# A change to a kernel

A Trainium2 kernel in raw Bass. Each change is traced through the code before it is run; then its result is given, and at the end why.

## The inputs

From the reference program:

~~~python
kernel_name = 'mk_flamingo_gated_d1_seqx_r4_eba8a0'
~~~

The reference program's inputs, by name, type and shape:

~~~text
x: float32 [2, 1024, 256]
ctx_1024: float32 [2, 77, 256]
g_xattn: float32 [1]
g_ffn: float32 [1]
L0_xattn_Wq: float32 [256, 256]
L0_xattn_bq: float32 [256]
L0_xattn_Wk: float32 [256, 256]
L0_xattn_bk: float32 [256]
L0_xattn_Wv: float32 [256, 256]
L0_xattn_bv: float32 [256]
L0_xattn_Wo: float32 [256, 256]
L0_xattn_bo: float32 [256]
L0_ffn_router_w: float32 [256, 8]
L0_ffn_w_in: float32 [8, 256, 256]
L0_ffn_b_in: float32 [8, 256]
L0_ffn_w_out: float32 [8, 256, 256]
L0_ffn_b_out: float32 [8, 256]
~~~

## The kernel

This version passes the check below. Parts that the changes do not touch are left out, as marked.

~~~python
from contextlib import ExitStack
import numpy as np
import concourse.bass as bass
from concourse import mybir
F32 = mybir.dt.float32
F32R = mybir.dt.float32r
F16 = mybir.dt.float16
I32 = mybir.dt.int32
U32 = mybir.dt.uint32
ALU = mybir.AluOpType
ACT = mybir.ActivationFunctionType
AX_X = mybir.AxisListType.X
P = 128
BATCH, SEQ, D = 2, 1024, 256
KV, NH, DH = 77, 16, 16
E, TOPK = 8, 2
TOK = BATCH * SEQ
TILES = TOK // P
BLK = 4
BLOCKS = TILES // BLK
BN = BLK * P
HH = NH // 2
HALF = HH * KV
CH = 5
XP = 3
REST = 2 * KV - P
PAD = 32 - REST
HT = TILES // BATCH
STAGES = [(0, 8), (8, 12), (12, 16)]
SIZE = [t1 - t0 for t0, t1 in STAGES]
GROUP = [0, 0, 1]
GT = [12, 4]
PAIRS = [GT[n] * P * TOPK for n in range(2)]
NT = [(PAIRS[n] - E) // P + E for n in range(2)]
JB = NT[0]
ALL = NT[0] + NT[1]
Q = TOPK * HT
SEGS = 3 * E
PACK = 8
WORDS = [-(-NT[n] // PACK) for n in range(2)]
LIST = WORDS[0] * PACK
XRING = 14
W = D + 1
XL = 8
HOLD = 15
REP = 12
YU = 5
YZ = 3
YC_AT = JB + 9
COMBINE_AT = JB + 7
YRING = 16
EPS = 1e-5
AFTER = {
# ... lines 54 to 92 left out
def empty_slots():
    t = np.zeros((NT[0] * P, W), np.float32)
    t[:, D] = PAIRS[0] + np.arange(NT[0] * P)
    return t
def build(nc, a, place):
    ctx = ExitStack()
    with ctx:
        early, late = ExitStack(), ExitStack()
        def sb(name, shape, dt, st=ctx):
            return st.enter_context(nc.sbuf_tensor(name, shape, dt))
        def sem(name):
            return ctx.enter_context(nc.semaphore(name))
# ... lines 105 to 117 left out
        zT_lo = sb("zT_lo", [P, 2, BN], F32R)
        c_sb = sb("c_sb", [P, 2, BN], F32)
        cT_hi = sb("cT_hi", [P, 2, BN], F32R)
        cT_lo = sb("cT_lo", [P, 2, BN], F32R)
# ... lines 122 to 157 left out
        def setup_view(n):
            at[0] += n
            return prob[:, at[0] - n:at[0]]
# ... lines 161 to 170 left out
        def mo(name, shape, dt):
            return sb(name, shape, dt, late)
# ... lines 173 to 215 left out
        def pair(name, n=2):
            return ctx.enter_context(nc.psum_tensor(name, [P, n, 512], F32))
        pG = pair("pG")
        pM = pair("pM")
        pA = pair("pA", 4)
        pS, pV = pA[:, 0:2, :], pA[:, 2:4, :]
        pL = [pG, pG, pM, pG]
        pR = [pG, pS, pG]
        slots = [nc.dram_tensor(f"slots{n}", [NT[n] * P, W], F32, kind="Internal").ap() for n in range(2)]
        y_rows = [nc.dram_tensor(f"y_rows{n}", [PAIRS[0] + NT[n] * P, D], F32, kind="Internal").ap()
                  for n in range(2)]
        s_x = [sem(f"s_x{b}") for b in range(BLOCKS)]
        s_ctx, s_wk, s_wv, s_cst, s_sel = sem("s_ctx"), sem("s_wk"), sem("s_wv"), sem("s_cst"), sem("s_sel")
        s_wq, s_wo, s_bias, s_brow, s_rw = sem("s_wq"), sem("s_wo"), sem("s_bias"), sem("s_brow"), sem("s_rw")
        s_stage = [sem("s_stage0"), sem("s_stage1")]
        s_bst = [sem("s_bst0"), sem("s_bst1")]
        s_fill = [sem(f"s_fill{n}") for n in range(BATCH)]
        s_first = [[sem(f"s_first{s}{h}") for h in range(2)] for s in range(len(STAGES))]
        s_second = [sem(f"s_second{s}") for s in range(len(STAGES))]
        pos_ready, row_ready, dst_ready = sem("pos_ready"), sem("row_ready"), sem("dst_ready")
        s_xl = [sem(f"s_xl{r}") for r in range(XL)]
        s_ys = [sem(f"s_ys{r}") for r in range(YRING)]
        s_yc = [sem(f"s_yc{t}") for t in range(GT[0] // 2)]
        s_out = sem("s_out")
        s_last, last_ready = [sem(f"s_last{t}") for t in range(GT[1])], sem("last_ready")
        dve_step, pool_step, act_step = sem("dve_step"), sem("pool_step"), sem("act_step")
        rep_ready, wq_h, wo_h, tg_ready = sem("rep_ready"), sem("wq_h"), sem("wo_h"), sem("tg_ready")
        wq_ready, wo_ready = sem("wq_ready"), sem("wo_ready")
        k_ps, kt_ready, v_ps, v_raw, v_ready, warm_ready = sem("k_ps"), sem("kt_ready"), sem("v_ps"), sem("v_raw"), sem("v_ready"), sem("warm_ready")
        kh_ready, kl_ready, k1_ready, ones_ready = sem("kh_ready"), sem("kl_ready"), sem("k1_ready"), sem("ones_ready")
        bo_ps, ob_ready, cst_ready, m_zero = sem("bo_ps"), sem("ob_ready"), sem("cst_ready"), sem("m_zero")
        bst_zero, bst_used, btab_ready, stage_used = sem("bst_zero"), sem("bst_used"), sem("btab_ready"), sem("stage_used")
        var1, var2, rstd1, rstd2 = sem("var1"), sem("var2"), sem("rstd1"), sem("rstd2")
        z_ready, zT_ps, z_hi, z_lo = sem("z_ready"), sem("zT_ps"), sem("z_hi"), sem("z_lo")
        q_ps, q_hi, q_lo = sem("q_ps"), sem("q_hi"), sem("q_lo")
        sm_ps, sm_red, mT_ps, m_ready = sem("sm_ps"), sem("sm_red"), sem("mT_ps"), sem("m_ready")
        s_ps, exp_done, pv_ps, normed = sem("s_ps"), sem("exp_done"), sem("pv_ps"), sem("normed")
        den_ps, c_hi, c_lo, o_ps = sem("den_ps"), sem("c_hi"), sem("c_lo"), sem("o_ps")
        x1_ready, z2_ready, z2T_ps, z2T_ready = sem("x1_ready"), sem("z2_ready"), sem("z2T_ps"), sem("z2T_ready")
        lg_ps, lg_ready = sem("lg_ps"), sem("lg_ready")
        dif_ready, e_ready, m_done, rank_ps = sem("dif_ready"), sem("e_ready"), sem("m_done"), sem("rank_ps")
        rank_taken = sem("rank_taken")
        ex_ready = sem("ex_ready")
        xT_ps, x_hi, x_lo = sem("xT_ps"), sem("x_hi"), sem("x_lo")
        h_ps, h_ready, hT_ps, h_hi, h_lo = sem("h_ps"), sem("h_ready"), sem("hT_ps"), sem("h_hi"), sem("h_lo")
        y_ps, y_ready, combined, out_ready = sem("y_ps"), sem("y_ready"), sem("combined"), sem("out_ready")
        def c(name):
            lo, hi = place[name]
            return cst[:, lo:hi]
        ident = c("ident")
        x_t = a["x"].rearrange("(b t p) d -> b p t d", p=P, t=BLK)
        out_t = a["out"].rearrange("(b t p) d -> b p t d", p=P, t=2)
        y_t = y_rows[0][0:PAIRS[0], :].rearrange("(k b t p) d -> k b p t d", p=P, t=2, k=TOPK)
        z2 = [z[:].rearrange("p (t w) -> p t w", w=W) for z in (z2a, z2b)]
        brow = z2a[0:1, 5 * W:5 * W + D]
        def y_of(k, u):
            if u == YU:
                return z2a[:, k * 2 * D:(k + 1) * 2 * D].rearrange("p (t d) -> p t d", t=2)
            if u >= YZ:
                return (cT_hi, cT_lo)[k][:, u - YZ, :].bitcast(F32).rearrange("p (t d) -> p t d", t=2)
            return yc[k][:, 2 * u:2 * u + 2, :]
        out_last = a["out"][GT[0] * P:TOK, :].rearrange("(t p) d -> t p d", p=P)
        def last_y(k, t):
            return yc[k][:, t, :]
        def z2_rows(b):
            return z2[b // 2][:, b % 2 * BLK:(b % 2 + 1) * BLK, 0:D]
        def xs(b):
            return x_sb[:, b * BLK:(b + 1) * BLK, :]
        def pz(b):
            return pG if b <= 1 else pM
        def m_slot(b, h):
            return (b + 1) % 2 if b else h
        def maxima(b, h):
            return b + 2 if b else h + 1
        def unit(blk, half):
            return (2 * blk + half) % 3
# ... lines 292 to 294 left out
            def two(w):
                return w.rearrange("(k p) n -> p k n", p=P)
# ... lines 297 to 329 left out
            def rows_sent(s):
                for h in range(2):
                    sp.wait_ge(s_first[s][h], 16 * (SIZE[s] // 2))
                sp.wait_ge(s_second[s], 16 * SIZE[s])
# ... lines 334 to 348 left out
            def outputs_there(n):
                for r in range(YRING):
                    sp.wait_ge(s_ys[r], 16 * len(range(r, (JB, ALL)[n], YRING)))
            def load_last(t):
                sp.dma_start(last_y(0, t), y_rows[1][t * P:(t + 1) * P, :]).then_inc(s_last[t], 16)
            def load_outputs(at):
                for k in range(TOPK):
                    sp.dma_start(y_of(k, at), y_t[k, at]).then_inc(s_yc[at], 16)
            def store(u):
                sp.wait_ge(out_ready, u + 1)
                sp.dma_start(out_t[u], x_sb[:, 2 * u:2 * u + 2, :]).then_inc(s_out, 16)
# ... lines 360 to 376 left out
        def _(pool):
            step = [0]
            def link(ins):
                step[0] += 1
                ins.then_inc(pool_step, 1)
                pool.wait_ge(pool_step, step[0])
            def inv_std(which, n, src, done):
                pool.wait_ge(src, n + 1)
                if which or n >= 3:
                    pool.wait_ge((z_ready, z2_ready)[which], n)
                link(nc.gpsimd.tensor_scalar(veps[:, which, :], mv[:, which, :, 1], EPS, None, ALU.add))
                link(nc.gpsimd.tensor_tensor(rstd[:, which, :], veps[:, which, :], half[:], ALU.pow))
                nc.gpsimd.tensor_tensor(nb[:, which, :], nm[:, which, :], rstd[:, which, :],
                                        ALU.mult).then_inc(done, 1)
            def split_weights(u0, u1):
                for u in range(u0, u1):
                    e, which = u // 2, u % 2
                    sl = slice(e * 2 * D, (e + 1) * 2 * D)
                    pool.wait_ge(s_stage[u % 2], 16 * (u // 2 + 1))
                    link(nc.gpsimd.tensor_copy(w_hi[which][:, sl], stage[:, u % 2, :]))
                    nc.gpsimd.tensor_tensor(w_lo[which][:, sl], stage[:, u % 2, :],
                                            w_hi[which][:, sl].bitcast(F32),
                                            ALU.subtract).then_inc(stage_used, 1)
# ... lines 400 to 403 left out
            def key_blocks(b, part, dst, done):
                for h in range(2):
                    nc.gpsimd.tensor_tensor(
                        dst[b][:, h, :].rearrange("p (h n) -> p h n", n=KV),
                        part[:, h, b * KV:(b + 1) * KV].unsqueeze(1).broadcast_to([P, HH, KV]),
                        c("mask_k").unsqueeze(2).broadcast_to([P, HH, KV]), ALU.mult).then_inc(done, 1)
            def key_columns(b, part, dst, done):
                for s, n, at in ((0, KV, 0), (1, P - KV, KV)):
                    nc.gpsimd.tensor_tensor(
                        dst[b][:, :, at:at + n], part[:, :, b * KV:b * KV + n],
                        c("parity")[:, s:s + 1].unsqueeze(1).broadcast_to([P, 2, n]), ALU.mult).then_inc(done, 1)
                for h in range(2):
                    nc.gpsimd.tensor_tensor(
                        dst[b][:, h, P:2 * P].rearrange("p (r c) -> p r c", c=32),
                        part[:, h, (b + 1) * KV - 32:(b + 1) * KV].unsqueeze(1).broadcast_to([P, 4, 32]),
                        c("mask_kr").rearrange("p (r c) -> p r c", c=32), ALU.mult).then_inc(done, 1)
            inv_std(0, 0, var1, rstd1)
            pool.wait_ge(wq_h, 1)
# ... lines 422 to 428 left out
            def value_block(n):
                b, part = n // 2, n % 2
                pool.wait_ge(v_raw, n + 1)
                size = (32, P)[part]
                parts = "p (a c) -> p a c"
                nc.gpsimd.tensor_tensor(
                    vb[:, b, part, :].rearrange(parts, c=size), vraw[:, n, :].rearrange(parts, c=size),
                    c(("mask_vm", "mask_vr")[part]).unsqueeze(1).broadcast_to([P, D // size, size]),
                    ALU.mult).then_inc(v_ready, 1)
            value_block(0)
            value_block(1)
# ... lines 440 to 461 left out
            def number_rows(s, k, h):
                t0, n = STAGES[s][0] % HT, SIZE[s] // 2
                pool.wait_ge(z2_ready, s + 2)
                if k:
                    pool.wait_ge(s_first[s][h], 16 * n)
                row = k * GT[GROUP[s]] + (0, 8, 0)[s] + h * n
                nc.gpsimd.tensor_copy(z2[int(s > 0)][:, t0 + h * n:t0 + (h + 1) * n, D:W],
                                      c("out_row")[:, row:row + n].unsqueeze(2)).then_inc(row_ready, 1)
            def send(s, k, t):
                q, h = k * SIZE[s] + t, 2 * t // SIZE[s]
                if q == 0:
                    pool.wait_ge(pos_ready, s + 1)
                    pool.wait_ge(s_fill[GROUP[s]], 16)
                if t % (SIZE[s] // 2) == 0:
                    pool.wait_ge(row_ready, 4 * s + 2 * k + h + 1)
                pool.indirect_dma_start(
                    out=slots[GROUP[s]], out_offset=bass.IndirectOffsetOnAxis(ap=pos_u[:, s, q:q + 1], axis=0),
                    in_=z2[int(s > 0)][:, STAGES[s][0] % HT + t, :], in_offset=None,
                ).then_inc(s_second[s] if k else s_first[s][h], 16)
            def scatter(j):
                pool.wait_ge(y_ready, j + 1)
                pool.wait_ge(dst_ready, j + 1)
                pool.indirect_dma_start(
                    out=y_rows[int(j >= JB)], out_offset=bass.IndirectOffsetOnAxis(ap=dst_i[:, j:j + 1], axis=0),
                    in_=y_sb[:, j % YRING, :], in_offset=None,
                ).then_inc(s_ys[j % YRING], 16)
            def send_stage(s):
                n = SIZE[s] // 2
                number_rows(s, 0, 0)
                number_rows(s, 0, 1)
                for t in range(SIZE[s]):
                    send(s, 0, t)
                    if s == 0 and t == 4:
                        inv_std(1, 2, var2, rstd2)
                for h in range(2):
                    number_rows(s, 1, h)
                    for t in range(h * n, (h + 1) * n):
                        send(s, 1, t)
# ... lines 500 to 506 left out
            for i in range(TOPK * SIZE[2]):
                k, t = i // SIZE[2], i % SIZE[2]
                if k and t % 2 == 0:
                    number_rows(2, 1, t // 2)
                send(2, k, t)
# ... lines 512 to 515 left out
        def _(act):
            act.wait_ge(s_ctx, 16)
            ctx4 = ctxT.rearrange("p k (b n) -> p k b n", b=BATCH)
            for k in range(2):
                nc.scalar.activation(ctx_rep[:, k, :, 0:KV], ctx4[:, k, :, :], ACT.Copy)
                nc.scalar.activation(ctx_rep[:, k, :, KV:P], ctx4[:, k, :, 0:P - KV], ACT.Copy)
                for b in range(BATCH):
                    last = nc.scalar.activation(ctx_rep[:, k, b, P:2 * P].rearrange("p (r c) -> p r c", c=32),
                                                ctx4[:, k, b, KV - 32:KV].unsqueeze(1).broadcast_to([P, 4, 32]),
                                                ACT.Copy)
            last.then_inc(rep_ready, 1)
            act.wait_ge(s_wq, 16)
            nc.scalar.activation(wq_hi[:].rearrange("p k n -> p (k n)"), stage[:, 0, :], ACT.Copy).then_inc(wq_h, 1)
            def split_z(b):
                act.wait_ge(zT_ps, 2 * b + 2)
                if b >= 1:
                    act.wait_ge(q_ps, 2 * b)
                for k in range(2):
                    nc.scalar.activation(zT_hi[:, k, :], pz(b)[:, k, :], ACT.Copy).then_inc(z_hi, 1)
            def split_q(b, h):
                act.wait_ge(q_ps, 2 * b + h + 1)
                if 2 * b + h >= 3:
                    act.wait_ge(s_ps, XP * (2 * b + h - 2))
                nc.scalar.activation(qT_hi[:, unit(b, h), :], pG[:, h, :], ACT.Identity,
                                     bias=bcol[:, h:h + 1]).then_inc(q_hi, 1)
            def negate_max(b, h):
                act.wait_ge(mT_ps, maxima(b, h))
                src = pG if b == 0 and h == 0 else pM
                nc.scalar.activation(m_sb[:, m_slot(b, h), :], src[:, 0, :], ACT.Copy,
                                     scale=-1.0).then_inc(m_ready, 1)
            def exp(b, s):
                h, t = s // XP, s % XP
                act.wait_ge(s_ps, 2 * XP * b + s + 1)
                if b >= 1 and t == 0:
                    act.wait_ge(pv_ps, 2 * (b - 1) + h + 1)
                at = (h * CH + 2 * t) * BN
                n = 1 if t == 2 else 2
                banks = pA[:, 2 * t % 4:2 * t % 4 + n, :]
                nc.scalar.activation(prob[:, at:at + n * BN].rearrange("p (a n) -> p a n", n=BN), banks,
                                     ACT.Exp).then_inc(exp_done, 1)
            def split_c(b):
                act.wait_ge(normed, 2 * (b + 1))
                if b >= 1:
                    act.wait_ge(o_ps, b)
                nc.scalar.activation(cT_hi[:], c_sb[:], ACT.Copy).then_inc(c_hi, 1)
            def copy_z2(b):
                act.wait_ge(z2T_ps, b + 1)
                if b >= 1:
                    act.wait_ge(lg_ps, b)
                nc.scalar.activation(z2T[:], pL[b][:], ACT.Copy).then_inc(z2T_ready, 1)
            def scaled(which, src, dst, done):
                for i in range(BLK):
                    last = nc.scalar.activation(dst[:, i, :], src[:, i, :], ACT.Identity, bias=nb[:, which, i:i + 1],
                                                scale=rstd[:, which, i:i + 1])
                last.then_inc(done, 1)
            def norm1(b):
                act.wait_ge(rstd1, b + 1)
                act.wait_ge(zT_ps, 2 * b)
                scaled(0, xs(b), z_sb, z_ready)
            def norm2(b):
                act.wait_ge(rstd2, b + 1)
                if b == 0:
                    act.wait_ge(bst_used, 2)
                    act.wait_ge(ob_ready, 1)
                elif b == 2:
                    act.wait_ge(q_ps, 2 * BLOCKS)
                    act.wait_ge(zT_ps, 2 * BLOCKS)
                    act.wait_ge(s_ps, XP * BLOCKS)
                scaled(1, xs(b), z2_rows(b), z2_ready)
            def router_exp(n):
                act.wait_ge(dif_ready, n + 1)
                t0 = n * GT[0]
                g = gd[:, t0:t0 + GT[n], :]
                nc.scalar.activation(g, g, ACT.Exp).then_inc(e_ready, 1)
            def take_v(n):
                act.wait_ge(v_ps, n + 1)
                nc.scalar.activation(vraw[:, n, :], pV[:, n % 2, 0:D], ACT.Copy).then_inc(v_raw, 1)
            act.wait_ge(s_bias, 16)
            split_z(0)
            take_v(0)
            take_v(1)
            split_q(0, 0)
            split_q(0, 1)
            act.wait_ge(s_sel, 16)
            nc.scalar.activation(sel[:].rearrange("p h n -> p (h n)"), sel_f, ACT.Copy).then_inc(cst_ready, 1)
            take_v(2)
            take_v(3)
            negate_max(0, 0)
            nc.scalar.activation(tri16[:, 0, :], c("tri"), ACT.Copy)
            nc.scalar.activation(ones_a[:], c("ones_a"), ACT.Copy)
            nc.scalar.activation(ones_b[:], c("ones_b"), ACT.Copy).then_inc(ones_ready, 1)
            act.wait_ge(s_wo, 16)
            nc.scalar.activation(wo_hi[:].rearrange("p k n -> p (k n)"), stage[:, 1, :], ACT.Copy).then_inc(wo_h, 1)
            act.wait_ge(s_brow, 32)
            nc.scalar.activation(tg[:], gates_in[:], ACT.Tanh).then_inc(tg_ready, 1)
            act.wait_ge(v_ps, 4)
            act.wait_ge(cst_ready, 1)
            for b in range(3):
                if b:
                    split_c(b - 1)
                exp(b, 0)
                exp(b, 1)
                split_z(b + 1)
                exp(b, 2)
                if b < 2:
                    act.dma_start(slots[b], a["empty"][0:NT[b] * P, :]).then_inc(s_fill[b], 16)
                if b == 0:
                    negate_max(0, 1)
                split_q(b + 1, 0)
                if b:
                    norm2(b - 1)
                else:
                    act.wait_ge(v_ready, 4)
                exp(b, 3)
                split_q(b + 1, 1)
                if b == 0:
                    act.wait_ge(k1_ready, 10)
                exp(b, 4)
                exp(b, 5)
                if b:
                    copy_z2(b - 1)
                if b < 2:
                    norm1(b + 2)
                negate_max(b + 1, 1)
            split_c(2)
            for s in range(3):
                exp(3, s)
            for s in range(3, 6):
                exp(3, s)
            norm2(2)
            split_c(3)
            copy_z2(2)
            def x_high(j):
                act.wait_ge(xT_ps, j + 1)
                if j >= 2:
                    act.wait_ge(h_ps, j - 1)
                nc.scalar.activation(xT_hi[:, j % 2, :], pS[:, 0, 0:D], ACT.Copy).then_inc(x_hi, 1)
            def gelu(j):
                act.wait_ge(h_ps, j + 1)
                if j >= 2:
                    act.wait_ge(hT_ps, j - 1)
                nc.scalar.activation(h_sb[:, j % 2, :], pM[:, j % 2, 0:D],
                                     ACT.Gelu_apprx_tanh).then_inc(h_ready, 1)
            def h_high(j):
                act.wait_ge(hT_ps, j + 1)
                if j >= 2:
                    act.wait_ge(y_ps, j - 1)
                nc.scalar.activation(hT_hi[:, j % 2, :], pS[:, 1, 0:D], ACT.Copy).then_inc(h_hi, 1)
            def take_y(j):
                act.wait_ge(y_ps, j + 1)
                if j >= YRING:
                    act.wait_ge(s_ys[j % YRING], 16 * (j // YRING))
                nc.scalar.activation(y_sb[:, j % YRING, :], pV[:, j % 2, 0:D], ACT.Copy).then_inc(y_ready, 1)
            def last_norm(i):
                if i == 0:
                    act.wait_ge(rstd2, BLOCKS)
                ins = nc.scalar.activation(z2_rows(3)[:, i, :], xs(3)[:, i, :], ACT.Identity,
                                           bias=nb[:, 1, i:i + 1], scale=rstd[:, 1, i:i + 1])
                if i == BLK - 1:
                    ins.then_inc(z2_ready, 1)
# ... lines 676 to 701 left out
        def _(dve):
            step = [0]
            def link(ins):
                step[0] += 1
                ins.then_inc(dve_step, 1)
                dve.wait_ge(dve_step, step[0])
            def stats(which, src, done):
                for i in range(BLK):
                    last = nc.vector.bn_stats(st6[:, which, i, :], src[:, i, :])
                link(last)
                for i in range(BLK):
                    last = nc.vector.bn_aggr(mv[:, which, i, :], st6[:, which, i, :])
                link(last)
                nc.vector.tensor_scalar(nm[:, which, :], mv[:, which, :, 0], -1.0, None, ALU.mult).then_inc(done, 1)
            def stats1(b):
                dve.wait_ge(s_x[b], 16)
                if b >= 1:
                    dve.wait_ge(rstd1, b)
                stats(0, xs(b), var1)
            def norm1(b):
                dve.wait_ge(rstd1, b + 1)
                if b >= 1:
                    dve.wait_ge(zT_ps, 2 * b)
                for i in range(BLK):
                    last = nc.vector.tensor_scalar(z_sb[:, i, :], xs(b)[:, i, :], mv[:, 0, i, 0:1],
                                                   rstd[:, 0, i:i + 1], ALU.subtract, ALU.mult)
                last.then_inc(z_ready, 1)
            def split_z(b):
                for k in range(2):
                    dve.wait_ge(z_hi, 2 * b + k + 1)
                    nc.vector.tensor_tensor(zT_lo[:, k, :], pz(b)[:, k, :], zT_hi[:, k, :].bitcast(F32),
                                            ALU.subtract).then_inc(z_lo, 1)
            def split_q(b, h):
                dve.wait_ge(q_hi, 2 * b + h + 1)
                u = unit(b, h)
                nc.vector.scalar_tensor_tensor(out=qT_lo[:, u, :], in0=pG[:, h, :], scalar=bcol[:, h:h + 1],
                                               in1=qT_hi[:, u, :].bitcast(F32), op0=ALU.add,
                                               op1=ALU.subtract).then_inc(q_lo, 1)
            def reduce_max(b, h, i):
                n = 8 * b + 4 * h + i
                if n == 0:
                    dve.wait_ge(m_zero, 2)
                elif i == 0 and (b == 0 or h == 0):
                    dve.wait_ge(mT_ps, b + 1)
                dst = mx[:, i, :].rearrange("p (r c) -> p r c", c=32)
                for g in range(2):
                    dve.wait_ge(sm_ps, 2 * n + g + 1)
                    nc.vector.tensor_reduce(dst[:, 2 * g:2 * g + 2, 2 * h:2 * h + 2],
                                            pM[:, g, 0:4 * KV].rearrange("p (r s n) -> p r s n", s=2, n=KV),
                                            AX_X, ALU.max).then_inc(sm_red, 1)
            def refine(b, h):
                dve.wait_ge(den_ps, 2 * b + h + 1)
                if b >= 1 and h == 0:
                    dve.wait_ge(c_hi, b)
                link(nc.vector.reciprocal(c_sb[:, h, :], pA[:, 3, :]))
            def normalise_attention(b, h):
                n = 2 * b + h
                dve.wait_ge(pv_ps, n + 1)
                nc.vector.tensor_tensor(c_sb[:, h, :], pA[:, 2, :], c_sb[:, h, :], ALU.mult).then_inc(normed, 1)
            def split_c(b):
                dve.wait_ge(c_hi, b + 1)
                if b >= 1:
                    dve.wait_ge(o_ps, b)
                nc.vector.tensor_tensor(cT_lo[:], c_sb[:], cT_hi[:].bitcast(F32), ALU.subtract).then_inc(c_lo, 1)
            def residual(b):
                if b == 0:
                    dve.wait_ge(tg_ready, 1)
                dve.wait_ge(o_ps, b + 1)
                x4 = xs(b).rearrange("p (a t) d -> p a (t d)", a=2)
                nc.vector.scalar_tensor_tensor(out=x4, in0=pG[:], scalar=tg[:, 0:1], in1=x4,
                                               op0=ALU.mult, op1=ALU.add).then_inc(x1_ready, 1)
            def residual_part(b, a):
                if a == 0:
                    dve.wait_ge(o_ps, b + 1)
                x4 = xs(b).rearrange("p (a t) d -> p a (t d)", a=2)
                ins = nc.vector.scalar_tensor_tensor(out=x4[:, a, :], in0=pG[:, a, :], scalar=tg[:, 0:1],
                                                     in1=x4[:, a, :], op0=ALU.mult, op1=ALU.add)
                if a == 1:
                    ins.then_inc(x1_ready, 1)
            def stats2_part(b, a):
                if a == 0:
                    dve.wait_ge(x1_ready, b + 1)
                    dve.wait_ge(rstd2, b)
                for i in (2 * a, 2 * a + 1):
                    last = nc.vector.bn_stats(st6[:, 1, i, :], xs(b)[:, i, :])
                link(last)
                for i in (2 * a, 2 * a + 1):
                    last = nc.vector.bn_aggr(mv[:, 1, i, :], st6[:, 1, i, :])
                link(last)
                if a == 1:
                    nc.vector.tensor_scalar(nm[:, 1, :], mv[:, 1, :, 0], -1.0, None, ALU.mult).then_inc(var2, 1)
            def stats2(b):
                dve.wait_ge(x1_ready, b + 1)
                if b >= 1:
                    dve.wait_ge(rstd2, b)
                stats(1, xs(b), var2)
            def take_logits(b):
                dve.wait_ge(lg_ps, b + 1)
                got = pL[b][:, 0, 0:BLK * REP * E].rearrange("p (t c) -> p t c", c=REP * E)
                nc.vector.tensor_copy(lg[:, b * BLK:(b + 1) * BLK, :], got[:, :, 0:E]).then_inc(lg_ready, 1)
# ... lines 802 to 805 left out
            for h in range(2):
                dve.wait_ge(k_ps, h + 1)
                last = nc.vector.tensor_scalar(kT[:, h, :], pS[:, h, 0:2 * KV], bcol[:, 2 + h:3 + h],
                                               DH ** -0.5, ALU.add, ALU.mult)
            link(last)
            link(nc.vector.tensor_copy(kT_hi[:].bitcast(F32R), kT[:]))
# ... lines 812 to 814 left out
            for h in range(2):
                nc.vector.tensor_tensor(
                    kb_hi[0][:, h, :].rearrange("p (h n) -> p h n", n=KV),
                    kT_hi[:, h, 0:KV].unsqueeze(1).broadcast_to([P, HH, KV]),
                    c("mask_k").unsqueeze(2).broadcast_to([P, HH, KV]), ALU.mult).then_inc(kh_ready, 1)
            stats1(1)
            split_q(0, 0)
# ... lines 822 to 826 left out
            def output_bias():
# ... lines 828 to 833 left out
                dve.wait_ge(s_brow, 32)
                link(nc.vector.tensor_tensor(brow[0:1, :], pG[0:1, 0, 0:D], brow[0:1, :], ALU.add))
                dve.wait_ge(m_zero, 1)
                link(nc.vector.tensor_copy(obias[0:1, :], brow[0:1, :]))
                nc.vector.tensor_tensor(obias[64:65, :], brow[0:1, :], obias[0:1, :].bitcast(F32),
                                        ALU.subtract).then_inc(ob_ready, 1)
            def over_e(t, n):
                return t[:, 0:SIZE[n]].unsqueeze(2).broadcast_to([P, SIZE[n], E])
            def e8(n):
                return c("iota_e8").unsqueeze(1).broadcast_to([P, SIZE[n], E])
            def by_e(t, n):
                return t[:, 0:E * SIZE[n]].rearrange("p (e t) -> p e t", e=E)
            def choose(n, k):
# ... lines 847 to 853 left out
                link(nc.vector.tensor_tensor(t_, from_, over, ALU.is_equal))
                link(nc.vector.tensor_tensor(t_, t_, e8(n), ALU.mult))
                link(nc.vector.tensor_reduce(red1[:, 0:s], t_, AX_X, ALU.min))
                link(nc.vector.tensor_tensor(hot, e8(n), over_e(red1, n), ALU.is_equal))
                if k == 0:
                    link(nc.vector.scalar_tensor_tensor(out=pr[:, 0:s, :], in0=hot, scalar=-3.0e38, in1=from_,
                                                        op0=ALU.mult, op1=ALU.add))
                else:
                    nc.vector.tensor_tensor(m16[:, 0:s, :], m1[:, 0:s, :], hot, ALU.add).then_inc(m_done, 1)
            def gates_start(n):
                t0, t1 = n * GT[0], n * GT[0] + GT[n]
                nc.vector.tensor_tensor(gd[:, t0:t1, 0:E], lg[:, t0:t1, :],
                                        topl[:, 0, t0:t1].unsqueeze(2).broadcast_to([P, GT[n], E]), ALU.subtract)
                link(nc.vector.tensor_tensor(gd[:, t0:t1, E], topl[:, 1, t0:t1], topl[:, 0, t0:t1], ALU.subtract))
                nc.vector.tensor_copy(gsum[:, t0:t1], topl[:, 0, t0:t1]).then_inc(dif_ready, 1)
            def gates_end(n):
                t0, t1 = n * GT[0], n * GT[0] + GT[n]
                dve.wait_ge(e_ready, n + 1)
                link(nc.vector.tensor_reduce(gsum[:, t0:t1], gd[:, t0:t1, 0:E], AX_X, ALU.add))
                link(nc.vector.reciprocal(ptop[:, 0, t0:t1], gsum[:, t0:t1]))
                link(nc.vector.tensor_scalar(ptop[:, 0, t0:t1], ptop[:, 0, t0:t1], tg[:, 1:2], None, ALU.mult))
                link(nc.vector.tensor_tensor(ptop[:, 1, t0:t1], ptop[:, 0, t0:t1], gd[:, t0:t1, E], ALU.mult))
            def count(n):
                s = SIZE[n]
                ps = pR[n][:, 1, :]
                dve.wait_ge(rank_ps, n + 1)
                nc.vector.tensor_copy(rk[:, 0:s, :], ps[:, 0:s * E].rearrange("p (t e) -> p t e", e=E))
                nc.vector.tensor_copy(by_e(cnt, n), ps[:, s * E:2 * s * E].rearrange("p (t e) -> p e t", e=E)
                                      ).then_inc(rank_taken, 1)
                dve.wait_ge(rank_taken, n + 1)
                link(nc.vector.tensor_tensor_scan(inc[:, 0:E * s], c(f"not_first_{s}"), cnt[:, 0:E * s], 0.0,
                                                  ALU.mult, ALU.add))
                nc.vector.tensor_tensor(base[:, 0:E * s], inc[:, 0:E * s], cnt[:, 0:E * s], ALU.subtract)
                return by_e(inc, n)[:, :, s - 1]
            def ceil_tiles(src, to):
                link(nc.vector.tensor_scalar(nt_i[:, to:to + E], src, float(P - 1), None, ALU.add))
                link(nc.vector.tensor_scalar(nt_s[:, to:to + E], nt_i[:, to:to + E], 7, None, ALU.logical_shift_right))
                link(nc.vector.tensor_copy(nt[:, to:to + E], nt_s[:, to:to + E]))
            def segments(upto):
                link(nc.vector.tensor_tensor_scan(ends[:, 0:upto], c("ones_s")[:, 0:upto], seg[:, 0:upto], 0.0,
                                                  ALU.mult, ALU.add))
                link(nc.vector.tensor_tensor(starts[:, 0:upto], ends[:, 0:upto], seg[:, 0:upto], ALU.subtract))
            def count_first():
                got = count(0)
                nc.vector.tensor_copy(total[:], got)
                nc.vector.tensor_copy(nt_i[:, 0:E], got)
                link(nc.vector.tensor_scalar(nt_i[:, E:2 * E], got, float(P - 1), None, ALU.add))
                link(nc.vector.tensor_scalar(nt_s[:], nt_i[:], 7, None, ALU.logical_shift_right))
                link(nc.vector.tensor_copy(nt[:], nt_s[:]))
                nc.vector.tensor_copy(seg[:, 0:E], nt[:, 0:E])
                link(nc.vector.tensor_tensor(seg[:, E:2 * E], nt[:, E:2 * E], nt[:, 0:E], ALU.subtract))
                segments(2 * E)
                nc.vector.tensor_scalar(limit[:], ends[:, 0:2 * E], float(P), None, ALU.mult)
                link(nc.vector.tensor_tensor(lead[:], starts[:, E:2 * E], nt[:, 0:E], ALU.subtract))
                link(nc.vector.scalar_tensor_tensor(out=up[:], in0=lead[:], scalar=float(P), in1=total[:],
                                                    op0=ALU.mult, op1=ALU.add))
            def count_second():
                link(nc.vector.tensor_tensor(tot2[:], total[:], count(1), ALU.add))
                ceil_tiles(tot2[:], 0)
                link(nc.vector.tensor_tensor(seg[:, 2 * E:SEGS], nt[:, 0:E], nt[:, E:2 * E], ALU.subtract))
                segments(SEGS)
            def count_third():
                ceil_tiles(count(2), 0)
                nc.vector.tensor_copy(seg[:, 0:E], nt[:, 0:E])
                link(nc.vector.tensor_copy(nt[:, E:2 * E], nt[:, 0:E]))
                segments(E)
            def place_pairs(n):
# ... lines 921 to 923 left out
                if n == 1:
                    link(nc.vector.tensor_tensor(b_, up[:].unsqueeze(2).broadcast_to([P, E, s]), b_, ALU.add))
                else:
                    link(nc.vector.scalar_tensor_tensor(out=b_, in0=starts[:, 0:E].unsqueeze(2).broadcast_to([P, E, s]),
                                                        scalar=float(P), in1=b_, op0=ALU.mult, op1=ALU.add))
                if n < 2:
                    nc.vector.tensor_tensor(jump[:], starts[:, (n + 1) * E:(n + 2) * E], ends[:, n * E:(n + 1) * E],
                                            ALU.subtract)
                link(nc.vector.tensor_tensor(p_, rk[:, 0:s, :], b_.rearrange("p e t -> p t e"), ALU.add))
                if n < 2:
                    over = [P, s, E]
                    link(nc.vector.tensor_tensor(g_, p_, limit[:, n * E:(n + 1) * E].unsqueeze(1).broadcast_to(over),
                                                 ALU.is_ge))
                    link(nc.vector.scalar_tensor_tensor(out=g_, in0=g_, scalar=float(P),
                                                        in1=jump[:].unsqueeze(1).broadcast_to(over),
                                                        op0=ALU.mult, op1=ALU.mult))
                    link(nc.vector.tensor_tensor(p_, p_, g_, ALU.add))
                for k, hot in enumerate((m1, m2)):
# ... lines 942 to 1016 left out
            def x_low(j):
                dve.wait_ge(x_hi, j + 1)
                nc.vector.tensor_tensor(xT_lo[:, j % 2, :], pS[:, 0, 0:D], xT_hi[:, j % 2, :].bitcast(F32),
                                        ALU.subtract).then_inc(x_lo, 1)
                nc.vector.tensor_copy(dst_i[:, j:j + 1], xg[:, j % XRING, D:W]).then_inc(dst_ready, 1)
            def h_low(j):
                dve.wait_ge(h_hi, j + 1)
                nc.vector.tensor_tensor(hT_lo[:, j % 2, :], pS[:, 1, 0:D], hT_hi[:, j % 2, :].bitcast(F32),
                                        ALU.subtract).then_inc(h_lo, 1)
            def combine(u, k):
                if k == 0:
                    dve.wait_ge(s_yc[u], 16 * TOPK)
                else:
                    dve.wait_ge(combined, u + 1)
                for t in (2 * u, 2 * u + 1):
                    last = nc.vector.scalar_tensor_tensor(
                        out=x_sb[:, t, :], in0=y_of(k, u)[:, t - 2 * u, :], scalar=ptop[:, k, t:t + 1],
                        in1=x_sb[:, t, :], op0=ALU.mult, op1=ALU.add)
                last.then_inc((combined, out_ready)[k], 1)
# ... lines 1036 to 1071 left out
            for i in range(GT[1]):
# ... lines 1073 to 1076 left out
                nc.vector.scalar_tensor_tensor(out=x_sb[:, t, :], in0=last_y(1, i), scalar=ptop[:, 1, t:t + 1],
                                               in1=x_sb[:, t, :], op0=ALU.mult, op1=ALU.add).then_inc(last_ready, 1)
        @block.tensor
        def _(pe):
            def product(out, pairs, extra=None):
                for n, (l, r) in enumerate(pairs):
                    last = nc.tensor.matmul(out, l, r, start=(n == 0), stop=(n == len(pairs) - 1))
                return last
# ... lines 1085 to 1101 left out
            def keep_busy(out, w, n):
                for _ in range(n):
                    nc.tensor.matmul(out, w[:, 0:P], w[:, 0:BN], start=True, stop=True)
            wq_flat = wq_hi[:].rearrange("p k n -> p (k n)")
            def transpose_z(b):
                pe.wait_ge(z_ready, b + 1)
                if b == 0:
                    pe.wait_ge(s_cst, 16)
                else:
                    pe.wait_ge(m_ready, maxima(b - 1, 0))
                for k in range(2):
                    for i in range(BLK):
                        last = nc.tensor.transpose(pz(b)[:, k, i * P:(i + 1) * P],
                                                   z_sb[:, i, k * P:(k + 1) * P], ident)
                    last.then_inc(zT_ps, 1)
            def make_q(b, h):
                pe.wait_ge(z_lo, 2 * b + 2)
                if b == 0:
                    pe.wait_ge(wq_ready, 1)
                elif b >= 2:
                    pe.wait_ge(x1_ready, b - 1)
                cols = slice(h * P, (h + 1) * P)
                product(pG[:, h, :], [(w[:, k, cols], z[:, k, :]) for k in range(2) for w, z in
                                      ((wq_hi, zT_hi), (wq_hi, zT_lo), (wq_lo, zT_hi))]).then_inc(q_ps, 1)
# ... lines 1126 to 1141 left out
            def transpose_max(b, h):
                pe.wait_ge(sm_red, 16 * b + 8 * (h + 1))
                dst = pM
                if b == 0 and h == 0:
                    pe.wait_ge(q_lo, 2)
                    dst = pG
                for i in range(BLK):
                    last = nc.tensor.transpose(dst[:, 0, i * P:(i + 1) * P], mx[:, i, :], ident)
                last.then_inc(mT_ps, 1)
            def score_terms(b, h):
                u, kb = unit(b, h), b // 2
                return [(kc_hi[kb][:, h, :], qT_hi[:, u, :]), (kc_hi[kb][:, h, :], qT_lo[:, u, :]),
                        (kc_lo[kb][:, h, :], qT_hi[:, u, :]), (sel[:, h, :], m_sb[:, m_slot(b, h), :])]
            def scores(b, h):
# ... lines 1156 to 1162 left out
                else:
                    pe.wait_ge(exp_done, XP * n)
                    pe.wait_ge(normed, n)
                terms = score_terms(b, h)
                for t, (left, right) in enumerate(terms):
# ... lines 1168 to 1173 left out
            def scores_rest(b, h):
                pe.wait_ge(exp_done, XP * (2 * b + h) + 1)
                product(pA[:, 0, :], [(left[:, P:2 * P], right) for left, right in score_terms(b, h)]).then_inc(s_ps, 1)
            def denominators(b, h):
                pe.wait_ge(exp_done, XP * (2 * b + h) + 2)
                for q in range(4):
                    nc.tensor.matmul(pA[32 * q:32 * q + 32, 3, :], c("mask_vm"), chunk(h, q),
                                     start=True, stop=False, tile_position=(0, 32 * q))
            def denominators_rest(b, h):
                pe.wait_ge(exp_done, XP * (2 * b + h + 1))
                nc.tensor.matmul(pA[:, 3, :], c("mask_vr"), chunk(h, 4), start=False, stop=True).then_inc(den_ps, 1)
            def values(b, h):
                if b == 0 and h == 0:
                    pe.wait_ge(v_ready, 4)
                for q in range(4):
                    at = h * P + 32 * q
                    nc.tensor.matmul(pA[32 * q:32 * q + 32, 2, :], vb[:, b // 2, 0, at:at + 32], chunk(h, q),
                                     start=True, stop=False, tile_position=(0, 32 * q))
            def values_rest(b, h):
                nc.tensor.matmul(pA[:, 2, :], vb[:, b // 2, 1, h * P:(h + 1) * P], chunk(h, 4),
                                 start=False, stop=True).then_inc(pv_ps, 1)
            def chunk(h, q):
                return prob[:, (h * CH + q) * BN:(h * CH + q + 1) * BN]
            def project(b):
                pe.wait_ge(c_lo, b + 1)
                if b == 0:
                    pe.wait_ge(ob_ready, 1)
# ... lines 1201 to 1208 left out
                for i in range(BLK):
                    t = slice(i * P, (i + 1) * P)
                    last = product(pG[:, i // 2, (i % 2) * D:(i % 2 + 1) * D],
                                   [(z[:, k, t], w[:, k, :]) for k in range(2) for z, w in
                                    ((cT_hi, wo_hi), (cT_hi, wo_lo), (cT_lo, wo_hi))]
                                   + [(ones_a[:], obias[:])])
                last.then_inc(o_ps, 1)
            def transpose_z2(b):
                pe.wait_ge(z2_ready, b + 1)
# ... lines 1218 to 1228 left out
            def logits(b):
                pe.wait_ge(z2T_ready, b + 1)
                if b == 0:
                    pe.wait_ge(s_rw, 16)
                for i in range(BLK):
                    last = product(pL[b][:, 0, i * REP * E:(i + 1) * REP * E].rearrange("p (r e) -> p r e", e=E),
                                   [(z2T[:, k, i * P:(i + 1) * P],
                                     rw[:, k, :].unsqueeze(1).broadcast_to([P, REP, E])) for k in range(2)])
                last.then_inc(lg_ps, 1)
            def ranks(n):
                pe.wait_ge(m_done, n + 1)
                if n == 0:
                    pe.wait_ge(lg_ready, 2)
                if n == 1:
                    pe.wait_ge(exp_done, 2 * XP * BLOCKS)
                w = SIZE[n] * E
                m = m16[:, 0:SIZE[n], :].rearrange("p t e -> p (t e)")
                nc.tensor.matmul(pR[n][:, 1, 0:w], tri16[:, 0, :], m, start=True, stop=True)
                nc.tensor.matmul(pR[n][:, 1, w:2 * w], tri16[:, 1, :], m, start=True,
                                 stop=True).then_inc(rank_ps, 1)
            def make_v(n):
                b, part = n // 2, n % 2
                if n == 0:
                    pe.wait_ge(rep_ready, 1)
                    pe.wait_ge(s_wv, 16)
                if n >= 2:
                    pe.wait_ge(v_raw, n - 1)
                product(pV[:, n % 2, 0:D], [(ctx_rep[:, kk, b, part * P:(part + 1) * P], wv_sb[:, kk, :])
                                            for kk in range(2)]).then_inc(v_ps, 1)
# ... lines 1258 to 1271 left out
            def output_bias():
                pe.wait_ge(s_wo, 16)
                pe.wait_ge(s_bias, 16)
                pe.wait_ge(q_lo, 4)
                product(pG[0:1, 0, 0:D], [(bcol[:, 4 + k:5 + k], stage[:, 1, k * D:(k + 1) * D])
                                          for k in range(2)]).then_inc(bo_ps, 1)
# ... lines 1278 to 1338 left out
            def transpose_x(j):
                pe.wait_ge(s_xl[j % XL], 16 * (j // XL + 1))
                if j >= 1:
                    pe.wait_ge(x_lo, j)
                else:
                    pe.wait_ge(exp_done, 2 * XP * BLOCKS)
                for k in range(2):
                    last = nc.tensor.transpose(pS[:, 0, k * P:(k + 1) * P],
                                               xg[:, j % XRING, k * P:(k + 1) * P], ident)
                last.then_inc(xT_ps, 1)
            def layer(out, hi, lo, w, e, ones):
                pairs = [(ones[:], btab[:, bass.ds(e * D, D)])]
                for k in range(2):
                    w_h = w_hi[w][:, bass.ds(e * 2 * D + k * D, D)]
                    w_l = w_lo[w][:, bass.ds(e * 2 * D + k * D, D)]
                    cols = slice(k * P, (k + 1) * P)
                    pairs += [(hi[:, cols], w_h), (lo[:, cols], w_h), (hi[:, cols], w_l)]
                return product(out, pairs)
            def first(j, e):
                pe.wait_ge(x_lo, j + 1)
                if j == 0:
                    pe.wait_ge(lg_ready, 3)
                if j >= 2:
                    pe.wait_ge(h_ready, j - 1)
                layer(pM[:, j % 2, 0:D], xT_hi[:, j % 2, :], xT_lo[:, j % 2, :], 0, e,
                      ones_a).then_inc(h_ps, 1)
            def transpose_h(j):
                pe.wait_ge(h_ready, j + 1)
                if j == 0:
                    pe.wait_ge(rank_taken, 2)
                if j == 1:
                    keep_busy(pM[:, 1, :], w_hi[0], 4)
                if j >= 1:
                    pe.wait_ge(h_lo, j)
                for k in range(2):
                    last = nc.tensor.transpose(pS[:, 1, k * P:(k + 1) * P],
                                               h_sb[:, j % 2, k * P:(k + 1) * P], ident)
                last.then_inc(hT_ps, 1)
            def second(j, e):
                pe.wait_ge(h_lo, j + 1)
                if j >= 2:
                    pe.wait_ge(y_ready, j - 1)
                if j == 0:
                    pe.wait_ge(normed, 2 * BLOCKS)
                layer(pV[:, j % 2, 0:D], hT_hi[:, j % 2, :], hT_lo[:, j % 2, :], 1, e,
                      ones_b).then_inc(y_ps, 1)
# ... lines 1385 to 1413 left out
def kernel(**inputs):
    import concourse.bacc as _bacc
    from concourse.bass_utils import run_bass_kernel_spmd as _run
    def rows(name, *shape):
        return np.ascontiguousarray(np.asarray(inputs[name]).reshape(shape))
    def turned(name):
        return np.ascontiguousarray(np.asarray(inputs[name]).T)
    const, place = constants()
    g = [np.asarray(inputs[n]).reshape(1, 1) for n in ("g_xattn", "g_ffn")]
    arrays = {
# ... lines 1424 to 1430 left out
        "gates": np.ascontiguousarray(np.tile(np.concatenate(g, 1), (P, 1))),
# ... lines 1432 to 1437 left out
    aps = {n: nc.dram_tensor(f"in_{n}", v.shape, mybir.dt.from_np(v.dtype), kind="ExternalInput").ap()
           for n, v in arrays.items()}
    aps["out"] = nc.dram_tensor("out_0", (TOK, D), F32, kind="ExternalOutput").ap()
# ... lines 1441 to 1444 left out
~~~

## The check

Each version is built for the chip and then run in the instruction-level simulator with its race detector on. The run must end, and the outputs must be finite and agree with the reference within bounds. A version can fail by a data race, a semaphore race, a deadlock, NaN or inf, wrong values, a read of memory that it has not written, or a refusal by the build. The simulator fills memory that was never written with NaN and refuses most reads of bytes that still belong to an earlier tile. The race detector takes semaphore waits and drains, with what follows from them, as order. Queue order serves between TensorE's matmuls and transposes, except in the row-tile case below; on another engine it does not order a compute instruction's write after an earlier compute instruction's read, whatever the distance. It also counts as data races, when nothing orders them, two engines on one PSUM bank and 32-partition quadrant, reads included; two matmuls from different row tiles of one tiling mode into one bank and quadrant; and two Pool instructions in which different Q7 cores both read or both write the same 16 partitions, the cores being counted from each operand's start partition. A wait on an engine's compute instruction covers its earlier compute instructions. Most reads of SBUF or PSUM bytes last written under another tensor's name are refused, padding included.

## Change 1, to the kernel above

~~~diff
--- before.py
+++ after.py
@@ -250,7 +250,7 @@
         q_ps, q_hi, q_lo = sem("q_ps"), sem("q_hi"), sem("q_lo")
         sm_ps, sm_red, mT_ps, m_ready = sem("sm_ps"), sem("sm_red"), sem("mT_ps"), sem("m_ready")
         s_ps, exp_done, pv_ps, normed = sem("s_ps"), sem("exp_done"), sem("pv_ps"), sem("normed")
-        den_ps, c_hi, c_lo, o_ps = sem("den_ps"), sem("c_hi"), sem("c_lo"), sem("o_ps")
+        den_ps, r_ready, c_hi, c_lo, o_ps = sem("den_ps"), sem("r_ready"), sem("c_hi"), sem("c_lo"), sem("o_ps")
         x1_ready, z2_ready, z2T_ps, z2T_ready = sem("x1_ready"), sem("z2_ready"), sem("z2T_ps"), sem("z2T_ready")
         lg_ps, lg_ready = sem("lg_ps"), sem("lg_ready")
         dif_ready, e_ready, m_done, rank_ps = sem("dif_ready"), sem("e_ready"), sem("m_done"), sem("rank_ps")
@@ -543,6 +543,13 @@
                 src = pG if b == 0 and h == 0 else pM
                 nc.scalar.activation(m_sb[:, m_slot(b, h), :], src[:, 0, :], ACT.Copy,
                                      scale=-1.0).then_inc(m_ready, 1)
+            def invert(b, h):
+                act.wait_ge(den_ps, 2 * b + h + 1)
+                if h == 0 and b >= 1:
+                    act.wait_ge(c_lo, b)
+                nc.scalar.activation(c_sb[:, h, :], pA[:, 3, :], ACT.Ln).then_inc(act_step, 1)
+                act.wait_ge(act_step, 2 * b + h + 1)
+                nc.scalar.activation(c_sb[:, h, :], c_sb[:, h, :], ACT.Exp, scale=-1.0).then_inc(r_ready, 1)
             def exp(b, s):
                 h, t = s // XP, s % XP
                 act.wait_ge(s_ps, 2 * XP * b + s + 1)
@@ -619,6 +626,7 @@
                 exp(b, 2)
                 if b < 2:
                     act.dma_start(slots[b], a["empty"][0:NT[b] * P, :]).then_inc(s_fill[b], 16)
+                invert(b, 0)
                 if b == 0:
                     negate_max(0, 1)
                 split_q(b + 1, 0)
@@ -634,14 +642,17 @@
                 exp(b, 5)
                 if b:
                     copy_z2(b - 1)
+                invert(b, 1)
                 if b < 2:
                     norm1(b + 2)
                 negate_max(b + 1, 1)
             split_c(2)
             for s in range(3):
                 exp(3, s)
+                invert(3, 0)
             for s in range(3, 6):
                 exp(3, s)
+                invert(3, 1)
             norm2(2)
             split_c(3)
             copy_z2(2)
@@ -750,14 +761,15 @@
                                             pM[:, g, 0:4 * KV].rearrange("p (r s n) -> p r s n", s=2, n=KV),
                                             AX_X, ALU.max).then_inc(sm_red, 1)
             def refine(b, h):
-                dve.wait_ge(den_ps, 2 * b + h + 1)
-                if b >= 1 and h == 0:
-                    dve.wait_ge(c_hi, b)
-                link(nc.vector.reciprocal(c_sb[:, h, :], pA[:, 3, :]))
+                dve.wait_ge(r_ready, 2 * b + h + 1)
+                link(nc.vector.tensor_tensor(pA[:, 3, :], pA[:, 3, :], c_sb[:, h, :], ALU.mult))
+                link(nc.vector.scalar_tensor_tensor(out=c_sb[:, h, :], in0=pA[:, 3, :], scalar=-2.0,
+                                                    in1=c_sb[:, h, :], op0=ALU.add, op1=ALU.mult))
             def normalise_attention(b, h):
                 n = 2 * b + h
                 dve.wait_ge(pv_ps, n + 1)
-                nc.vector.tensor_tensor(c_sb[:, h, :], pA[:, 2, :], c_sb[:, h, :], ALU.mult).then_inc(normed, 1)
+                nc.vector.scalar_tensor_tensor(out=c_sb[:, h, :], in0=pA[:, 2, :], scalar=-1.0, in1=c_sb[:, h, :],
+                                               op0=ALU.mult, op1=ALU.mult).then_inc(normed, 1)
             def split_c(b):
                 dve.wait_ge(c_hi, b + 1)
                 if b >= 1:
~~~

### Trace

1. The diff, hunk by hunk.
   - Semaphore line: adds `r_ready` next to `den_ps`.
   - New ACT helper `invert(b, h)`: reads PSUM `pA[:, 3, :]`, writes `c_sb[:, h, :]` twice (Ln, then Exp with scale -1). It waits on `den_ps`, `c_lo` and `act_step`, and raises `act_step` and `r_ready`.
   - Main ACT loop, first insertion: `invert(b, 0)` between the `s_fill` DMA and `negate_max(0, 1)`.
   - Main ACT loop, second insertion: `invert(b, 1)` after `copy_z2(b - 1)`. After the loop, `invert(3, 0)` and `invert(3, 1)` sit at the indentation of `exp(3, s)`.
   - DVE `refine`: the wait on `den_ps` becomes `r_ready`, the wait on `c_hi` goes, and two operations on `pA[:, 3, :]` and `c_sb` replace the reciprocal.
   - DVE `normalise_attention`: multiplies by -1 as well.

2. Arithmetic of the new path. With d the denominator and r = exp(-ln d), `refine` puts u = d·r into bank 3 of `pA`, then `c_sb` = (u - 2)·r. `normalise_attention` gives -(pV)·(u - 2)·r = pv·(2 - u)·r. That is one Newton step for 1/d, so the sign and form are right. The sums of exponentials are positive for Ln.

3. Are the operands legal? `pA` and `c_sb` are F32. The Trainium skill allows VectorE and ScalarE to read PSUM and to write it with 4-byte dtypes, with at most one VectorE tensor input from PSUM. Each new DVE instruction has one PSUM input (`pA[:, 3, :]` or `pA[:, 2, :]`) and one SBUF input. ACT reads PSUM and writes SBUF. These are legal.

4. Who orders `c_sb`? For b ≥ 1, `invert(b, 0)` overwrites `c_sb[:, 0, :]`, whose last readers are ACT `split_c(b - 1)` and DVE `split_c(b - 1)`. The DVE one ends with `.then_inc(c_lo, 1)` after `dve.wait_ge(c_hi, b)` in that call, so `act.wait_ge(c_lo, b)` covers both readers. That also replaces the removed `c_hi` wait in `refine`. `invert(b, 1)` follows on the same queue after that wait, so its half is covered too.

5. Is the Ln result ordered before Exp? For (0,0) the wait is `act_step` ≥ 1, for (0,1) it is 2, for (2,1) it is 6. One increment per call matches this over the first six calls, on the printed lines. Whether `act_step` is also used in left-out lines cannot be told. `refine` then waits `r_ready` ≥ 2b + h + 1, which comes after the second activation.

6. Is bank 3 shared safely? DVE writes it only after `r_ready`, so after the ACT Ln read, and PE wrote it before `den_ps`. The printed branch of `scores` waits `exp_done` and `normed` ≥ n before it reuses banks, and `normed` follows both DVE operations through `link`. The full body of `scores` is partly left out. Meanwhile the value matmuls use bank 2, not bank 3.

7. Can the first loop trips progress? In `invert(0, 0)`, ACT waits `den_ps` ≥ 1. `denominators_rest(0, 0)` waits `exp_done` ≥ XP·1 = 3. ACT has already issued `exp(0, 0)`, `exp(0, 1)`, `exp(0, 2)`, so `exp_done` reaches 3. For b = 2, h = 0 the need is 3·5 = 15, and exps through (2,2) give 12 + 3 = 15. For (2,1), 3·6 = 18 with exps through (2,5) gives 18. These are satisfied from the ACT side. The PE issue order between these and `scores(0, 1)`, which needs `negate_max(0, 1)` behind `invert(0, 0)`, stands partly in left-out lines and is not judged.

8. Do the calls after the loop run once, after three exps? The lines are
   `for s in range(3):` / `exp(3, s)` / `invert(3, 0)`.
   `invert(3, 0)` is in the loop body, so the ACT order is exp(3,0), invert(3,0), exp(3,1), invert(3,0), exp(3,2), invert(3,0). The same holds for `invert(3, 1)` with s = 3, 4, 5.

9. First trip, s = 0. Before it, three blocks of six exps have made `exp_done` = 18. `exp(3, 0)` raises it to 19. Then `invert(3, 0)` executes `act.wait_ge(den_ps, 2 * b + h + 1)`, which is `den_ps` ≥ 7. Could the count already be 7? `den_ps` is raised on the printed lines only by `denominators_rest`, once per call. The seventh call in (b, h) order is (3, 0); the six calls of blocks 0 to 2 give 6.

10. What does that seventh increment need? `denominators_rest(3, 0)` has `pe.wait_ge(exp_done, XP * (2 * b + h + 1))` = 3·7 = 21. `exp_done` is raised only by `.then_inc(exp_done, 1)` in ACT `exp`, and the 20th and 21st increments come from `exp(3, 1)` and `exp(3, 2)`. Both stand behind the blocked wait on ACT's in-order queue. Could an (3, 1) call supply the seventh count instead? It waits for 3·8 = 24, which is further away.

11. So ACT waits for PE's `den_ps` = 7, and PE waits for ACT's `exp_done` = 21 with the count at 19. DVE `refine(3, 0)` then waits `r_ready` ≥ 7 and adds no way out. The cycle does not depend on timing.

12. The remaining repeats would also be wrong if reached: three calls of `invert(3, 0)` would raise `r_ready` three times and rewrite `c_sb` while DVE may be refining it. They lie behind the stop, since the second call comes after the first one's wait.

13. Weighing. The arithmetic, operand rules and `c_sb` ordering hold on the printed lines. The certain fault is the call inside the `for s in range(3)` loop, which stops ACT at `exp_done` = 19 on every schedule. The possible races in step 12 come only after it. The forecast is a deadlock in the last block.

Verdict before the run: it deadlocks (chance of passing: 2 in 100).

### Result

The version deadlocked.

~~~text
DeadlockException: Deadlock detected!
simulate(): machine quiescent with 52 timeline(s) still parked — deadlock:
  core 0 I-1036: parked on SemWait { wait: SyncWait { sync_type: semaphore, id: 214, ant_name: Some("den_ps"), wait_mode: sem_ge_imm, wait_value: Some(7), wait_reg: None }, receive_overhead_ns: 4 }
  core 0 I-113: parked on SemWait { wait: SyncWait { sync_type: semaphore, id: 210, ant_name: Some("s_ps"), wait_mode: sem_ge_imm, wait_value: Some(24), wait_reg: None }, receive_overhead_ns: 0 }
  core 0 I-2043: parked on SemWait { wait: SyncWait { sync_type: semaphore, id: 215, ant_name: Some("r_ready"), wait_mode: sem_ge_imm, wait_value: Some(7), wait_reg: None }, receive_overhead_ns: 7 }
[cut]
~~~

## Trying a fix

Steps 8 to 10 found it: the parked `den_ps` wait for 7 is that of `invert(3, 0)` inside the `exp` loop, and `r_ready` 7 follows from it. The rest is cut. Each call has to run once, after its three exps; `invert(3, 1)` has the same slip.

~~~diff
--- before.py
+++ after.py
@@ -650,8 +650,8 @@
             for s in range(3):
                 exp(3, s)
-                invert(3, 0)
+            invert(3, 0)
             for s in range(3, 6):
                 exp(3, s)
-                invert(3, 1)
+            invert(3, 1)
             norm2(2)
             split_c(3)
~~~

With the calls after their loops, `exp_done` reaches 21 and 24 before the waits for `den_ps` 7 and 8, and `act_step` and `r_ready` get one increment per half. Two risks rest on left-out lines: `invert(3, 1)` now stands before `norm2(2)`, which a PE order with the z2 transposes first could turn into a cycle, and `act_step` may be used elsewhere. Neither shows on printed lines, so a pass is likelier. Chance of passing: 73 in 100.

The patched version passed the check.

The run confirms that one call per half, after its three `exp` calls, lets the last block finish; the patched version was not run on a chip. The patch cures the fault and gives up no part of the change. Both dedents were tested together, so neither is proven alone. The doubts about `norm2(2)` and `act_step` did not show in the check. `invert(3, 1)` could also stand after `norm2(2)`, before `split_c(3)`; that was not tried.

## Why change 1 failed

The deciding rule comes from the code: a wait must not precede, on its own queue, the increments it depends on. Before the change, `refine` made the `den_ps` wait on DVE, whose queue raises no `exp_done`, so ACT could run on. A chip would hang too, since the waits are unsatisfiable on any schedule (not run), which the Trainium skill lists as a kernel-level cause of hangs.

The trace in hindsight. The forecast of the trace was right. Steps 8 to 11 decided it, and they hold. Step 10 names the 21 that `denominators_rest(3, 0)` needs; `denominators(3, 0)` already asks for 20, so the tensor queue may stop there, and the cycle is the same.

Steps 5, 6 and 7 left doubts resting on unprinted lines (other uses of `act_step`, the rest of `scores`, the tensor order around `negate_max(0, 1)`). The run reached the wait for 7, so the earlier blocks progressed, and the patched version, which keeps those lines, settles the doubts for the check. The repeats of step 12 were never reached; the patched version calls each once.

To carry over. When a change adds a wait on another engine's result to a loop body, count for each trip, the first one first, whether that result needs increments which the same queue makes only after the wait, in that trip, in a later one or after the loop.
